# Two conditioned grouped convolutions, each followed by an expert-mixed pointwise layer

A Trainium2 kernel in raw Bass, and a series of changes to it. Each change is traced through the code, then its result is given.

The kernel takes 32 samples in pairs A and B. Each sample passes through a grouped convolution written as Toeplitz matmuls and a pointwise mix whose matrix is a softmax-weighted sum of eight experts plus a scaled identity, and then through a second such pair of layers. The float32 operands of these layers are scaled by powers of two and split into fp16 high and low parts. GPSIMD builds the mix matrices and reduces maxima across partitions, the scalar engine evacuates PSUM with scale and bias, the vector engine splits values, and the sync queue moves data. A uses `banks[0]` to `banks[3]` and B uses `banks[4]` to `banks[7]`. Hand-written semaphores, which count per sample and per bank, order the engines, with the first pair and some turns unrolled around loops over the remaining pairs.

## The inputs

The reference program's inputs, by name, type and shape:

~~~text
x: float32 [32, 128, 2048]
cond_128: float32 [32, 128]
fside_S_0: float32 [128]
L0_cond_weight: float32 [128, 32, 9]
L0_cond_c_weight: float32 [128, 128]
L1_cond_W0: float32 [128, 128]
L1_cond_b0: float32 [128]
L1_cond_W1: float32 [128, 128]
L1_cond_b1: float32 [128]
L1_cond_W2: float32 [128, 8]
L1_cond_b2: float32 [8]
L1_cond_weight: float32 [8, 128, 128, 1]
L1_cond_bias_k: float32 [8, 128]
L2_cond_weight: float32 [128, 32, 9]
L2_cond_c_weight: float32 [128, 128]
L3_cond_W0: float32 [128, 128]
L3_cond_b0: float32 [128]
L3_cond_W1: float32 [128, 128]
L3_cond_b1: float32 [128]
L3_cond_W2: float32 [128, 8]
L3_cond_b2: float32 [8]
L3_cond_weight: float32 [8, 128, 128, 1]
L3_cond_bias_k: float32 [8, 128]
~~~

## The kernel

This version passes the check below.

~~~python
from contextlib import ExitStack
import concourse.bass as bass
from concourse import mybir
F32 = mybir.dt.float32
F16 = mybir.dt.float16
I32 = mybir.dt.int32
ALU = mybir.AluOpType
ACT = mybir.ActivationFunctionType
AX = mybir.AxisListType
MAX = bass.bass_isa.ReduceOp.max
P = 128
NB = 32
L = 2048
G = 4
CG = P // G
K = 9
PH = P // CG
N = L // PH
NE = 8
REACH = 3
NS = 2
A, B = 0, 1
PAIRS = NB // NS
HALF = P // 2
FRONT, WHOLE, BACK = 0, 1, 2
MOVES = 3 * PH
MID_MOVES = 4
SPREADS = 4
HI, LO = 0, 1
PASSES = ((HI, HI), (HI, LO), (LO, HI))
EXPONENT = 0x7F800000
TOP = 2.0 ** 14
TINY = 2.0 ** -60
S_X, S_MIX0, S_CONV1, S_MIX1, S_OUT, S_MORE = 0, 1, 2, 3, 4, 5
NSC = S_MORE + G - 1
B_CONV = (0, 2)
B_MIX0 = (1, 4, 5, 6)
B_MIX1 = 3
NBIAS = NSC - 1
def small_constants():
    shapes = [("cond_t0", P, NB), ("fside0", P, 1)]
    for l in range(2):
        shapes += [(f"w0_{l}", P, P), (f"b0_{l}", P, 1), (f"w1_{l}", P, P), (f"b1_{l}", P, 1), (f"w2_{l}", P, NE),
                   (f"b2_{l}", NB, NE), (f"bias_k{l}", NE, P), (f"cw_t{l}", P, P)]
    places, at = {}, 0
    for name, rows, columns in shapes:
        places[name] = (rows, columns, at)
        at += columns
    return places, at
SMALL, SMALL_COLUMNS = small_constants()
def build(nc, t, out):
    ctx = ExitStack()
    with ctx:
        def sb(name, shape, dt=F32):
            return ctx.enter_context(nc.sbuf_tensor(name, shape, dt))
        def sem(name):
            return ctx.enter_context(nc.semaphore(name))
        eye = sb("eye_sb", [P, P])
        toep = [sb(f"toep{l}", [P, G, PH, REACH, CG]) for l in range(2)]
        conv_rows = [sb(f"conv_rows{l}", [P, CG * K]) for l in range(2)]
        experts = [sb(f"experts{l}", [P, NE, P]) for l in range(2)]
        small = sb("small", [P, SMALL_COLUMNS])
        def packed(name, l=0):
            rows, columns, at = SMALL[f"{name}{l}"]
            return small[0:rows, at:at + columns]
        cond_t, fside = packed("cond_t"), packed("fside")
        cw_t, w0, w1, w2, b0, b1, b2, bias_k = ([packed(name, l) for l in range(2)] for name in
                                                ("cw_t", "w0_", "w1_", "w2_", "b0_", "b1_", "b2_", "bias_k"))
        hid = [sb(f"hid{l}", [P, 2, NB]) for l in range(2)]
        logit = [sb(f"logit{l}", [NB, NE]) for l in range(2)]
        top = [sb(f"top{l}", [NB, 1]) for l in range(2)]
        expo = [sb(f"expo{l}", [NB, NE]) for l in range(2)]
        total = [sb(f"total{l}", [NB, 1]) for l in range(2)]
        att = [sb(f"att{l}", [NB, NE]) for l in range(2)]
        att_diag = [sb(f"att_diag{l}", [NB, NB, NE]) for l in range(2)]
        att_t = [sb(f"att_t{l}", [NE, NB]) for l in range(2)]
        ones = sb("ones", [NB, P])
        att_all = [sb(f"att_all{l}", [P, NB, NE]) for l in range(2)]
        eye_scaled = [sb(f"eye_scaled{l}", [P, P]) for l in range(2)]
        toep_high = [sb(f"toep_high{l}", [P, G, PH, REACH, CG], F16) for l in range(2)]
        toep_part = [sb(f"toep_part{l}", [P, 3, G, PH, REACH, CG], F16) for l in range(2)]
        biases = sb("biases", [P, NB, NBIAS])
        row_top = sb("row_top", [P, 2, NE])
        first_row = sb("first_row", [P, 1])
        first_row_all = sb("first_row_all", [P, 1])
        stats = sb("stats", [P, 6])
        stats_all = sb("stats_all", [P, 6])
        weight_scale = sb("weight_scale", [P, 4])
        weight_undo = sb("weight_undo", [P, 4])
        grow = sb("grow", [P, NSC])
        shift = sb("shift", [P, NSC])
        x_in = [sb(f"x_in{s}", [P, L]) for s in range(NS)]
        x_max = [sb(f"x_max{s}", [P, 1]) for s in range(NS)]
        x_seen = [sb(f"x_seen{s}", [P, 1]) for s in range(NS)]
        x_all = [sb(f"x_all{s}", [P, 1]) for s in range(NS)]
        bound = [sb(f"bound{s}", [P, NSC]) for s in range(NS)]
        power = [sb(f"power{s}", [P, NSC]) for s in range(NS)]
        scale = [sb(f"scale{s}", [P, NSC]) for s in range(NS)]
        factor = [sb(f"factor{s}", [P, 4]) for s in range(NS)]
        affine_next = [sb(f"affine_next{s}", [P, 4 + NBIAS]) for s in range(NS)]
        affine = [sb(f"affine{s}", [P, 4 + NBIAS]) for s in range(NS)]
        x_ph = [sb(f"x_ph{s}", [P, 2, PH, N], F16) for s in range(NS)]
        conv_in = [[sb(f"conv_in{l}_{s}", [P, 3, G, N + 2], F16) for s in range(NS)] for l in range(2)]
        mid_low = [sb(f"mid_low{s}", [P, G, N], F16) for s in range(NS)]
        mix_in = [sb(f"mix_in{s}", [P, 2, PH, N], F16) for s in range(NS)]
        value = [sb(f"value{s}", [P, 4, N]) for s in range(NS)]
        y_out = [sb(f"y_out{s}", [P, L]) for s in range(NS)]
        expert_rows = [y_out[l][:, 0:NE * P].rearrange("p (k i) -> p k i", i=P) for l in range(2)]
        prod = [sb(f"prod{l}", [P, NE, P]) for l in range(2)]
        mat = [sb(f"mat{l}", [P, P]) for l in range(2)]
        mat_half = [[sb(f"mat_half{l}_{s}", [P, 2, P], F16) for s in range(NS)] for l in range(2)]
        banks = [ctx.enter_context(nc.psum_tensor(f"bank{i}", [P, N], F32)) for i in range(8)]
        load_rows = [(expert_rows[0], t["expert_rows0"]), (conv_rows[1][:], t["conv_rows1"]),
                     (expert_rows[1], t["expert_rows1"])]
        load_rest = [(experts[0], t["experts0"]), (toep[1], t["toep1"]), (experts[1], t["experts1"])]
        toep_loaded = sem("toep_loaded")
        small_loaded = sem("small_loaded")
        rest_loaded = sem("rest_loaded")
        rows_loaded = sem("rows_loaded")
        scale_ready = sem("weight_scale_ready")
        toep_high_ready = [sem(f"toep_high_ready{l}") for l in range(2)]
        toep_spread = [sem(f"toep_spread{l}") for l in range(2)]
        residual_added = sem("residual_added")
        more_rows_loaded = sem("more_rows_loaded")
        REST = 16 * len(load_rest)
        x_loaded = [sem(f"x_loaded{s}") for s in range(NS)]
        x_max_ready = sem("x_max_ready")
        x_all_ready = sem("x_all_ready")
        x_scale_ready = sem("x_scale_ready")
        x_high = sem("x_high")
        x_split = sem("x_split")
        x_moved = [sem(f"x_moved{s}") for s in range(NS)]
        mid_moved = [sem(f"mid_moved{s}") for s in range(NS)]
        affine_ready = sem("affine_ready")
        product = [sem(f"product{k}") for k in range(4)]
        valued = [sem(f"valued{k}") for k in range(3)]
        split = [sem(f"split{k}") for k in range(3)]
        y_ready = sem("y_ready")
        y_stored = [sem(f"y_stored{s}") for s in range(NS)]
        mat_ready = [sem(f"mat_ready{l}") for l in range(2)]
        pool_step = sem("pool_step")
        dve_step = sem("dve_step")
        ones_ready = sem("ones_ready")
        borders_zero = sem("borders_zero")
        first_row_ready = sem("first_row_ready")
        first_row_reduced = sem("first_row_reduced")
        toep_ready = sem("toep_ready")
        stats_ready = sem("stats_ready")
        stats_reduced = sem("stats_reduced")
        att_all_ready = sem("att_all_ready")
        router_product = sem("router_product")
        router_hidden = sem("router_hidden")
        logit_ready = sem("logit_ready")
        exp_ready = sem("exp_ready")
        att_ready = sem("att_ready")
        att_t_ready = sem("att_t_ready")
        spread_product = sem("spread_product")
        conv_bias_product = sem("conv_bias_product")
        mix_bias_product = sem("mix_bias_product")
        def sample(i, s):
            return i * NS + s
        def repeats(i):
            return not isinstance(i, int) or i > 0
        def layer_input(k, s, half, q):
            if k != 1:
                return mix_in[s][:, half, q, :]
            return conv_in[1][s][:, WHOLE, q, 1:N + 1] if half == HI else mid_low[s][:, q, :]
        def spread_toep(queue, l):
            queue.wait_ge(toep_high_ready[l], 1)
            for kind, row in ((FRONT, 0), (BACK, HALF)):
                for to in (0, HALF):
                    queue.dma_start(toep_part[l][to:to + HALF, kind], toep_high[l][row:row + HALF]
                                    ).then_inc(toep_spread[l], 16)
        block = ctx.enter_context(nc.Block())
        @block.sync
        def _(sp):
            def load_x(b, s):
                sp.dma_start(x_in[s][:], t["x"][bass.ds(b, 1), :, :].rearrange("b (g i) l -> (b i) g l", i=CG)
                             ).then_inc(x_loaded[s], 16)
            def move_x(i, s):
                def move(half, p, kind, row):
                    sp.dma_start(conv_in[0][s][row:row + CG, kind, :, 1:N + 1], x_ph[s][:, half, p, :]
                                 ).then_inc(x_moved[s], 16)
                sp.wait_ge(x_high, sample(i, s) + 1)
                for p in range(PH):
                    move(HI, p, WHOLE, CG * p)
                    move(HI, p, FRONT if CG * p < HALF else BACK, CG * p)
                sp.wait_ge(x_split, sample(i, s) + 1)
                for p in range(PH):
                    move(LO, p, FRONT if CG * p < HALF else BACK, (CG * p + HALF) % P)
            def move_mid(i, s):
                whole = conv_in[1][s][:, WHOLE, :, 1:N + 1]
                sp.wait_ge(split[1], PH * (sample(i, s) + 1))
                for kind, high, low in ((FRONT, 0, HALF), (BACK, HALF, 0)):
                    dst = conv_in[1][s][:, kind, :, 1:N + 1]
                    sp.dma_start(dst[high:high + HALF], whole[high:high + HALF]).then_inc(mid_moved[s], 16)
                    sp.dma_start(dst[low:low + HALF], mid_low[s][high:high + HALF]).then_inc(mid_moved[s], 16)
            def store(i, s):
                b = sample(i, s)
                sp.wait_ge(y_ready, PH * (b + 1))
                sp.dma_start(out[bass.ds(b, 1), :, :].rearrange("b c l -> (b c) l"), y_out[s][:]
                             ).then_inc(y_stored[s], 16)
            sp.dma_start(conv_rows[0][:], t["conv_rows0"]).then_inc(rows_loaded, 16)
            load_x(0, A)
            sp.dma_start(eye[:], t["eye"]).then_inc(toep_loaded, 16)
            sp.dma_start(toep[0][:], t["toep0"]).then_inc(toep_loaded, 16)
            sp.dma_start(small[:], t["small"]).then_inc(small_loaded, 16)
            load_x(1, B)
            move_x(0, A)
            for dst, src in load_rows:
                sp.dma_start(dst, src).then_inc(more_rows_loaded, 16)
            move_x(0, B)
            for dst, src in load_rest:
                sp.dma_start(dst[:], src).then_inc(rest_loaded, 16)
            for s in (A, B):
                load_x(sample(1, s), s)
            spread_toep(sp, 1)
            def turn(i, last, load):
                move_mid(i, A)
                if not repeats(i):
                    move_x(1, A)
                    load_x(sample(2, A), A)
                    move_mid(0, B)
                    move_x(1, B)
                    load_x(sample(2, B), B)
                    store(0, A)
                    return
                store(i - 1, B)
                if not last:
                    for s in (A, B):
                        move_x(i + 1, s)
                        if load:
                            load_x(sample(i + 2, s), s)
                move_mid(i, B)
                store(i, A)
            turn(0, False, True)
            turn(1, False, True)
            with sp.Fori(2, PAIRS - 2) as i:
                turn(i, False, True)
            turn(PAIRS - 2, False, False)
            turn(PAIRS - 1, True, False)
            store(PAIRS - 1, B)
            for s in range(NS):
                sp.wait_ge(y_stored[s], 16 * PAIRS)
        @block.gpsimd
        def _(pool):
            SUMS = 5
            def all_reduce(i, s):
                b = sample(i, s)
                pool.wait_ge(x_max_ready, b + 1)
                nc.gpsimd.tensor_tensor(x_seen[s][:], x_max[s][:], x_max[s][:], ALU.add)
                nc.gpsimd.partition_all_reduce(x_all[s][:], x_max[s][:], P, MAX).then_inc(x_all_ready, 1)
            def mix_matrix(l, i, s, place):
                b = sample(i, s)
                done = place * SUMS
                if s or repeats(i):
                    pool.wait_ge(mat_ready[l], b)
                weight = att_all[l][:, bass.ds(b, 1), :].rearrange("p b k -> p (b k)").unsqueeze(2).broadcast_to([P, NE, P])
                nc.gpsimd.tensor_tensor(prod[l][:], experts[l][:], weight, ALU.mult).then_inc(pool_step, 1)
                half, n = NE // 2, 1
                while half:
                    pool.wait_ge(pool_step, done + n)
                    nc.gpsimd.tensor_tensor(prod[l][:, 0:half, :], prod[l][:, 0:half, :],
                                            prod[l][:, half:2 * half, :], ALU.add).then_inc(pool_step, 1)
                    half, n = half // 2, n + 1
                if repeats(i):
                    pool.wait_ge(product[2 * l + 1], PH * (b - NS + 1))
                pool.wait_ge(pool_step, done + n)
                nc.gpsimd.tensor_tensor(mat_half[l][s][:, HI, :], prod[l][:, 0, :], eye_scaled[l][:], ALU.add)
                nc.gpsimd.tensor_tensor(mat[l][:], prod[l][:, 0, :], eye_scaled[l][:], ALU.add).then_inc(pool_step, 1)
                pool.wait_ge(pool_step, done + n + 1)
                nc.gpsimd.tensor_tensor(mat_half[l][s][:, LO, :], mat[l][:], mat_half[l][s][:, HI, :], ALU.subtract
                                        ).then_inc(mat_ready[l], 1)
            nc.gpsimd.memset(ones[:], 1.0).then_inc(ones_ready, 1)
            pool.wait_ge(first_row_ready, 1)
            nc.gpsimd.partition_all_reduce(first_row_all[:], first_row[:], P, MAX).then_inc(first_row_reduced, 1)
            all_reduce(0, A)
            spread_toep(pool, 0)
            all_reduce(0, B)
            pool.wait_ge(stats_ready, 1)
            nc.gpsimd.partition_all_reduce(stats_all[:], stats[:], P, MAX).then_inc(stats_reduced, 1)
            pool.wait_ge(att_all_ready, 1)
            pool.wait_ge(rest_loaded, REST)
            mix_matrix(0, 0, A, 0)
            mix_matrix(0, 0, B, 1)
            mix_matrix(1, 0, A, 2)
            def turn(i):
                for s in (A, B):
                    all_reduce(i, s)
                for n, (l, j, s) in enumerate(((0, i, A), (1, i - 1, B), (0, i, B), (1, i, A))):
                    mix_matrix(l, j, s, 4 * i - 1 + n)
            turn(1)
            with pool.Fori(2, PAIRS) as i:
                turn(i)
            mix_matrix(1, PAIRS - 1, B, 4 * PAIRS - 1)
        @block.scalar
        def _(act):
            def high_x(i, s):
                b = sample(i, s)
                act.wait_ge(x_scale_ready, b + 1)
                if repeats(i):
                    act.wait_ge(x_moved[s], 16 * MOVES * i)
                nc.scalar.activation(x_ph[s][:, HI, :, :], x_in[s][:].rearrange("c (n p) -> c p n", p=PH),
                                     ACT.Identity, scale=scale[s][:, S_X:S_X + 1]).then_inc(x_high, 1)
            def evacuate(k, i, s, qs=range(4)):
                b = sample(i, s)
                for q in qs:
                    act.wait_ge(product[k], 4 * b + q + 1)
                    if k < 3:
                        dst, done = value[s][:, q, :], valued[k]
                    else:
                        dst, done = y_out[s][:].rearrange("c (n p) -> c p n", p=PH)[:, q, :], y_ready
                    col = 4 + (B_CONV[0], B_MIX0[q], B_CONV[1], B_MIX1)[k]
                    nc.scalar.activation(dst, banks[4 * s + q][:], ACT.Identity, bias=affine[s][:, col:col + 1],
                                         scale=affine[s][:, k:k + 1]).then_inc(done, 1)
            high_x(0, 0)
            act.wait_ge(small_loaded, 16)
            for l in range(2):
                act.wait_ge(router_product, l + 1)
                nc.scalar.activation(hid[l][:, 0, :], banks[4 + l][:, 0:NB], ACT.Gelu, bias=b0[l]).then_inc(router_hidden, 1)
            for l in range(2):
                act.wait_ge(router_product, l + 3)
                nc.scalar.activation(hid[l][:, 1, :], banks[4 + l][:, NB:2 * NB], ACT.Gelu, bias=b1[l]).then_inc(router_hidden, 1)
            for l in range(2):
                act.wait_ge(logit_ready, l + 1)
                nc.scalar.activation(expo[l][:], logit[l][:], ACT.Exp, accum_out=total[l][:]).then_inc(exp_ready, 1)
            high_x(0, 1)
            def output(i, s):
                if repeats(i):
                    act.wait_ge(y_stored[s], 16 * i)
                evacuate(3, i, s)
            def high_toep(l):
                act.wait_ge(scale_ready, 1)
                act.wait_ge(residual_added, 1)
                nc.scalar.activation(toep_high[l][:].rearrange("p g q m c -> p (g q m c)"),
                                     toep[l][:].rearrange("p g q m c -> p (g q m c)"), ACT.Identity,
                                     scale=weight_scale[:, 2 * l:2 * l + 1]).then_inc(toep_high_ready[l], 1)
            act.wait_ge(affine_ready, 1)
            evacuate(0, 0, A)
            act.wait_ge(affine_ready, 2)
            evacuate(0, 0, B, (0, 1))
            high_toep(1)
            evacuate(1, 0, A)
            evacuate(0, 0, B, (2, 3))
            high_x(1, A)
            evacuate(1, 0, B)
            evacuate(2, 0, A, (0,))
            high_x(1, B)
            evacuate(2, 0, A, (1, 2, 3))
            output(0, A)
            def turn(i, last):
                act.wait_ge(affine_ready, sample(i, A) + 1)
                evacuate(0, i, A)
                evacuate(2, i - 1, B)
                evacuate(1, i, A)
                output(i - 1, B)
                act.wait_ge(affine_ready, sample(i, B) + 1)
                evacuate(0, i, B, (0,))
                if not last:
                    high_x(i + 1, A)
                evacuate(0, i, B, (1, 2, 3))
                evacuate(2, i, A, (0,))
                if not last:
                    high_x(i + 1, B)
                    evacuate(2, i, A, (1, 2, 3))
                    evacuate(1, i, B)
                else:
                    evacuate(2, i, A, (1,))
                    evacuate(1, i, B)
                    evacuate(2, i, A, (2, 3))
                output(i, A)
            turn(1, False)
            with act.Fori(2, PAIRS - 1) as i:
                turn(i, False)
            turn(PAIRS - 1, True)
            evacuate(2, PAIRS - 1, B)
            output(PAIRS - 1, B)
        @block.vector
        def _(dve):
            before, made = [0], [0]
            PER_TURN = 3 * NS * 4 + NS * 2 + NS * 5
            def step(ins, turn=1):
                made[0] += 1
                ins.then_inc(dve_step, 1)
                dve.wait_ge(dve_step, before[0] + made[0] + PER_TURN * (turn - 1))
            def largest_x(i, s):
                dve.wait_ge(x_loaded[s], 16 * (i + 1))
                nc.vector.tensor_reduce(x_max[s][:], x_in[s][:], AX.X, ALU.max, apply_absolute_value=True
                                        ).then_inc(x_max_ready, 1)
            def scale_x(i, s, turn):
                dve.wait_ge(x_all_ready, sample(i, s) + 1)
                step(nc.vector.tensor_scalar(bound[s][:, S_X:S_X + 1], x_all[s][:], 1 / TOP, TINY, ALU.mult, ALU.max), turn)
                step(nc.vector.tensor_scalar(power[s][:, S_X:S_X + 1].bitcast(I32), bound[s][:, S_X:S_X + 1].bitcast(I32),
                                             EXPONENT, None, ALU.bitwise_and), turn)
                nc.vector.reciprocal(scale[s][:, S_X:S_X + 1], power[s][:, S_X:S_X + 1]).then_inc(x_scale_ready, 1)
            def low_x(i, s):
                dve.wait_ge(x_high, sample(i, s) + 1)
                nc.vector.scalar_tensor_tensor(x_ph[s][:, LO, :, :], x_in[s][:].rearrange("c (n p) -> c p n", p=PH),
                                               scale[s][:, S_X:S_X + 1], x_ph[s][:, HI, :, :], ALU.mult, ALU.subtract
                                               ).then_inc(x_split, 1)
            def scale_values(i, s, turn):
                b = sample(i, s)
                rest = slice(S_X + 1, NSC)
                step(nc.vector.scalar_tensor_tensor(bound[s][:, rest], grow[:, rest], bound[s][:, S_X:S_X + 1],
                                                    shift[:, rest], ALU.mult, ALU.add), turn)
                step(nc.vector.tensor_scalar(power[s][:, rest].bitcast(I32), bound[s][:, rest].bitcast(I32), EXPONENT,
                                             None, ALU.bitwise_and), turn)
                step(nc.vector.reciprocal(scale[s][:, rest], power[s][:, rest]), turn)
                step(nc.vector.tensor_tensor(factor[s][:], power[s][:, 0:4], weight_undo[:], ALU.mult), turn)
                nc.vector.tensor_tensor(affine_next[s][:, 0:4], scale[s][:, 1:5], factor[s][:], ALU.mult)
                step(nc.vector.tensor_tensor(affine_next[s][:, 4:4 + NBIAS], scale[s][:, rest],
                                             biases[:, bass.ds(b, 1), :].rearrange("p b c -> p (b c)"), ALU.mult), turn)
            def halve(k, i, s, turn, qs=range(4)):
                b = sample(i, s)
                for q in qs:
                    dve.wait_ge(valued[k], 4 * b + q + 1)
                    step(nc.vector.tensor_copy(layer_input(k, s, HI, q), value[s][:, q, :]), turn)
                    nc.vector.tensor_tensor(layer_input(k, s, LO, q), value[s][:, q, :],
                                            layer_input(k, s, HI, q), ALU.subtract).then_inc(split[k], 1)
            def flat_toep(a):
                return a.rearrange("p g q m c -> p (g q m c)")
            def high_toep(l):
                ins = nc.vector.tensor_scalar(flat_toep(toep_high[l][:]), flat_toep(toep[l][:]),
                                              weight_scale[:, 2 * l:2 * l + 1], None, ALU.mult)
                ins.then_inc(toep_high_ready[l], 1)
            def low_toep(l):
                dve.wait_ge(toep_high_ready[l], 1)
                nc.vector.scalar_tensor_tensor(flat_toep(toep_part[l][:, WHOLE]), flat_toep(toep[l][:]),
                                               weight_scale[:, 2 * l:2 * l + 1], flat_toep(toep_high[l][:]), ALU.mult,
                                               ALU.subtract).then_inc(toep_ready, 1)
            def add_residual(l):
                for g in range(G):
                    own = toep[l][:, g, :, 1, :]
                    ins = nc.vector.tensor_tensor(own, own, eye[:].rearrange("p (q i) -> p q i", q=PH), ALU.add)
                if l == 0:
                    step(ins)
                else:
                    ins.then_inc(residual_added, 1)
            for l in range(2):
                for s in range(NS):
                    nc.vector.memset(conv_in[l][s][:, :, :, 0:1], 0.0)
                    last = nc.vector.memset(conv_in[l][s][:, :, :, N + 1:N + 2], 0.0)
            last.then_inc(borders_zero, 1)
            dve.wait_ge(rows_loaded, 16)
            nc.vector.tensor_reduce(first_row[:], conv_rows[0][:], AX.X, ALU.add, apply_absolute_value=True
                                    ).then_inc(first_row_ready, 1)
            largest_x(0, 0)
            dve.wait_ge(first_row_reduced, 1)
            step(nc.vector.tensor_scalar(first_row_all[:], first_row_all[:], 1.0, None, ALU.add))
            step(nc.vector.tensor_scalar(weight_undo[:, 0:1], first_row_all[:], 1 / TOP, None, ALU.mult))
            step(nc.vector.tensor_scalar(weight_undo[:, 0:1].bitcast(I32), weight_undo[:, 0:1].bitcast(I32), EXPONENT,
                                         None, ALU.bitwise_and))
            step(nc.vector.reciprocal(weight_scale[:, 0:1], weight_undo[:, 0:1]))
            scale_x(0, 0, 1)
            dve.wait_ge(toep_loaded, 32)
            add_residual(0)
            high_toep(0)
            low_x(0, 0)
            low_toep(0)
            dve.wait_ge(small_loaded, 16)
            for l in range(2):
                dve.wait_ge(router_product, l + 5)
                step(nc.vector.tensor_tensor(logit[l][:], banks[4 + l][0:NB, 128:128 + NE], b2[l], ALU.add))
                step(nc.vector.tensor_reduce(top[l][:], logit[l][:], AX.X, ALU.max))
                nc.vector.tensor_scalar(logit[l][:], logit[l][:], top[l][:], None, ALU.subtract).then_inc(logit_ready, 1)
            largest_x(0, B)
            for l in range(2):
                dve.wait_ge(exp_ready, l + 1)
                step(nc.vector.reciprocal(total[l][:], total[l][:]))
                step(nc.vector.tensor_scalar(att[l][:], expo[l][:], total[l][:], None, ALU.mult))
                nc.vector.tensor_tensor(att_diag[l][:], eye[0:NB, 0:NB].unsqueeze(2).broadcast_to([NB, NB, NE]),
                                        att[l][:].unsqueeze(1).broadcast_to([NB, NB, NE]), ALU.mult).then_inc(att_ready, 1)
            scale_x(0, B, 1)
            for l in range(2):
                dve.wait_ge(spread_product, l + 1)
                nc.vector.tensor_copy(att_t[l][:], banks[4 + l][0:NE, 160:160 + NB]).then_inc(att_t_ready, 1)
            low_x(0, B)
            dve.wait_ge(more_rows_loaded, 16 * len(load_rows))
            for l in range(2):
                ins = nc.vector.tensor_reduce(row_top[:, l, :], expert_rows[l], AX.X, ALU.add,
                                              apply_absolute_value=True)
            step(ins)
            for l in range(2):
                nc.vector.tensor_reduce(stats[:, 2 * l:2 * l + 1], row_top[:, l, :], AX.X, ALU.max)
            nc.vector.tensor_reduce(stats[:, 1:2], conv_rows[1][:], AX.X, ALU.add, apply_absolute_value=True)
            dve.wait_ge(conv_bias_product, 1)
            for l in range(2):
                nc.vector.tensor_scalar(biases[:, :, B_CONV[l]], banks[6][:, NB * l:NB * (l + 1)], fside, None, ALU.add)
            dve.wait_ge(mix_bias_product, 1)
            for h in range(G):
                nc.vector.tensor_copy(biases[:, :, B_MIX0[h]], banks[7][:, NB * h:NB * (h + 1)])
            step(nc.vector.tensor_copy(biases[:, :, B_MIX1], banks[7][:, G * NB:(G + 1) * NB]))
            for col, b in ((3, B_CONV[0]), (5, B_CONV[1])):
                nc.vector.tensor_reduce(stats[:, col:col + 1], biases[:, :, b], AX.X, ALU.max, apply_absolute_value=True)
            nc.vector.tensor_reduce(stats[:, 4:5], banks[7][:, 0:G * NB], AX.X, ALU.max, apply_absolute_value=True
                                    ).then_inc(stats_ready, 1)
            dve.wait_ge(stats_reduced, 1)
            nc.vector.tensor_scalar(stats_all[:, 3:6], stats_all[:, 3:6], 1 / TOP, None, ALU.mult)
            step(nc.vector.tensor_scalar(stats_all[:, 0:3], stats_all[:, 0:3], 1.0, None, ALU.add))
            step(nc.vector.tensor_scalar(weight_undo[:, 1:4], stats_all[:, 0:3], 1 / TOP, None, ALU.mult))
            step(nc.vector.tensor_scalar(weight_undo[:, 1:4].bitcast(I32), weight_undo[:, 1:4].bitcast(I32), EXPONENT,
                                         None, ALU.bitwise_and))
            step(nc.vector.reciprocal(weight_scale[:, 1:4], weight_undo[:, 1:4]))
            nc.vector.drain().then_inc(scale_ready, 1)
            for l in range(2):
                by = weight_scale[:, 2 * l + 1:2 * l + 2]
                nc.vector.tensor_scalar(eye_scaled[l][:], eye[:], by, None, ALU.mult)
                last = nc.vector.tensor_scalar(att_all[l][:], banks[4 + l][:, 256:512].rearrange("p (b k) -> p b k", k=NE),
                                               by, None, ALU.mult)
            last.then_inc(att_all_ready, 1)
            row0, row1, row2 = first_row_all[:], stats_all[:, 0:1], stats_all[:, 1:2]
            more = slice(S_MORE, NSC)
            nc.vector.memset(grow[:, S_OUT:S_OUT + 1], 0.0)
            nc.vector.memset(shift[:, S_OUT:S_OUT + 1], 1.0)
            nc.vector.tensor_copy(grow[:, S_MIX0:S_MIX0 + 1], row0)
            nc.vector.tensor_copy(shift[:, S_MIX0:S_MIX0 + 1], stats_all[:, 3:4])
            nc.vector.tensor_tensor(grow[:, S_CONV1:S_CONV1 + 1], row0, row1, ALU.mult)
            step(nc.vector.tensor_scalar(shift[:, S_CONV1:S_CONV1 + 1], stats_all[:, 3:4], row1, stats_all[:, 4:5],
                                         ALU.mult, ALU.add))
            nc.vector.tensor_tensor(grow[:, S_MIX1:S_MIX1 + 1], grow[:, S_CONV1:S_CONV1 + 1], row2, ALU.mult)
            nc.vector.tensor_scalar(shift[:, S_MIX1:S_MIX1 + 1], shift[:, S_CONV1:S_CONV1 + 1], row2, stats_all[:, 5:6],
                                    ALU.mult, ALU.add)
            for a in (grow, shift):
                last = nc.vector.tensor_copy(a[:, more], a[:, S_CONV1:S_CONV1 + 1].broadcast_to([P, G - 1]))
            step(last)
            def next_affine(i, s):
                if repeats(i):
                    dve.wait_ge(y_ready, PH * (sample(i, s) - 1))
                nc.vector.tensor_copy(affine[s][:], affine_next[s][:]).then_inc(affine_ready, 1)
            scale_values(0, A, 1)
            next_affine(0, A)
            scale_values(0, B, 1)
            next_affine(0, B)
            halve(0, 0, A, 1)
            dve.wait_ge(rest_loaded, REST)
            add_residual(1)
            halve(0, 0, B, 1, (0, 1))
            low_toep(1)
            halve(1, 0, A, 1)
            largest_x(1, A)
            halve(0, 0, B, 1, (2, 3))
            scale_x(1, A, 1)
            low_x(1, A)
            halve(1, 0, B, 1)
            scale_values(1, A, 1)
            largest_x(1, B)
            scale_x(1, B, 1)
            halve(2, 0, A, 1, (0,))
            low_x(1, B)
            halve(2, 0, A, 1, (1, 2, 3))
            scale_values(1, B, 1)
            before[0], made[0] = made[0], 0
            def turn(i, last):
                made[0] = 0
                next_affine(i, A)
                halve(0, i, A, i, (0,))
                if not last:
                    largest_x(i + 1, A)
                halve(0, i, A, i, (1, 2, 3))
                halve(2, i - 1, B, i, (0,))
                if not last:
                    largest_x(i + 1, B)
                halve(2, i - 1, B, i, (1, 2, 3))
                halve(1, i, A, i)
                if not last:
                    scale_x(i + 1, A, i)
                next_affine(i, B)
                halve(0, i, B, i, (0,))
                if not last:
                    low_x(i + 1, A)
                halve(0, i, B, i, (1,))
                if not last:
                    scale_values(i + 1, A, i)
                halve(0, i, B, i, (2, 3))
                if not last:
                    scale_x(i + 1, B, i)
                halve(2, i, A, i, (0,))
                if not last:
                    low_x(i + 1, B)
                    halve(2, i, A, i, (1, 2, 3))
                    halve(1, i, B, i)
                    scale_values(i + 1, B, i)
                    assert made[0] == PER_TURN
                else:
                    halve(2, i, A, i, (1,))
                    halve(1, i, B, i)
                    halve(2, i, A, i, (2, 3))
            turn(1, False)
            with dve.Fori(2, PAIRS - 1) as i:
                turn(i, False)
            turn(PAIRS - 1, True)
            halve(2, PAIRS - 1, B, PAIRS - 1)
        @block.tensor
        def _(pe):
            def conv_bank(l, s, q):
                bank = banks[4 * s + q]
                used = []
                for m in range(REACH):
                    for kind, phases in ((FRONT, range(0, PH // 2)), (WHOLE, range(PH)), (BACK, range(PH // 2, PH))):
                        if any(0 <= PH * (m - 1) + p - q + K // 2 < K for p in phases):
                            used.append((m, kind))
                for n, (m, kind) in enumerate(used):
                    for g in range(G):
                        last = nc.tensor.matmul(bank[CG * g:CG * (g + 1), :], toep_part[l][:, kind, g, q, m, :],
                                                conv_in[l][s][:, kind, g, m:m + N], start=n == 0,
                                                stop=n == len(used) - 1, tile_position=(0, CG * g))
                last.then_inc(product[2 * l], 1)
            def conv(l, i, s, qs=range(PH)):
                b = sample(i, s)
                if l == 0:
                    pe.wait_ge(x_moved[s], 16 * MOVES * (i + 1))
                else:
                    pe.wait_ge(mid_moved[s], 16 * MID_MOVES * (i + 1))
                for q in qs:
                    if l == 0 and repeats(i):
                        pe.wait_ge(y_ready, 4 * (b - NS) + q + 1)
                    conv_bank(l, s, q)
            def mix(l, i, s):
                b = sample(i, s)
                pe.wait_ge(mat_ready[l], b + 1)
                pe.wait_ge(split[2 * l], 4 * (b + 1))
                for h in range(G):
                    bank = banks[4 * s + h]
                    for n, (w, x) in enumerate(PASSES):
                        flags = dict(start=n == 0, stop=n == len(PASSES) - 1)
                        if l == 0:
                            for p in range(PH):
                                last = nc.tensor.matmul(bank[CG * p:CG * (p + 1), :],
                                                        mat_half[0][s][:, w, CG * h:CG * (h + 1)],
                                                        mix_in[s][:, x, p, :], tile_position=(0, CG * p), **flags)
                        else:
                            last = nc.tensor.matmul(bank[:], mat_half[1][s][:, w, :], mix_in[s][:, x, h, :], **flags)
                    last.then_inc(product[2 * l + 1], 1)
            pe.wait_ge(small_loaded, 16)
            for l in range(2):
                nc.tensor.matmul(banks[4 + l][:, 0:NB], w0[l], cond_t, start=True, stop=True).then_inc(router_product, 1)
            for l in range(2):
                last = nc.tensor.matmul(banks[6][:, NB * l:NB * (l + 1)], cw_t[l], cond_t, start=True, stop=True)
            last.then_inc(conv_bias_product, 1)
            for l in range(2):
                pe.wait_ge(router_hidden, l + 1)
                nc.tensor.matmul(banks[4 + l][:, NB:2 * NB], w1[l], hid[l][:, 0, :], start=True, stop=True
                                 ).then_inc(router_product, 1)
            for l in range(2):
                pe.wait_ge(router_hidden, l + 3)
                nc.tensor.matmul(banks[4 + l][0:NB, 128:128 + NE], hid[l][:, 1, :], w2[l], start=True, stop=True
                                 ).then_inc(router_product, 1)
            pe.wait_ge(toep_loaded, 32)
            pe.wait_ge(ones_ready, 1)
            for l in range(2):
                pe.wait_ge(att_ready, l + 1)
                nc.tensor.matmul(banks[4 + l][0:NE, 160:160 + NB], att[l][:], eye[0:NB, 0:NB], start=True, stop=True)
                nc.tensor.matmul(banks[4 + l][:, 256:512], ones[:], att_diag[l][:].rearrange("p b k -> p (b k)"),
                                 start=True, stop=True).then_inc(spread_product, 1)
            pe.wait_ge(borders_zero, 1)
            pe.wait_ge(toep_spread[0], 16 * SPREADS)
            pe.wait_ge(toep_ready, 1)
            conv(0, 0, A, (0,))
            pe.wait_ge(att_t_ready, 2)
            for h in range(G):
                for p in range(PH):
                    nc.tensor.matmul(banks[7][CG * p:CG * (p + 1), NB * h:NB * (h + 1)],
                                     bias_k[0][:, CG * h:CG * (h + 1)], att_t[0][:], start=True, stop=True,
                                     tile_position=(0, CG * p))
            nc.tensor.matmul(banks[7][:, G * NB:(G + 1) * NB], bias_k[1], att_t[1][:], start=True, stop=True
                             ).then_inc(mix_bias_product, 1)
            conv(0, 0, A, (1, 2, 3))
            pe.wait_ge(att_all_ready, 1)
            conv(0, 0, B, (0, 1))
            mix(0, 0, A)
            conv(0, 0, B, (2, 3))
            mix(0, 0, B)
            pe.wait_ge(toep_spread[1], 16 * SPREADS)
            pe.wait_ge(toep_ready, 2)
            conv(1, 0, A)
            mix(1, 0, A)
            def turn(i, last=False):
                conv(0, i, A)
                conv(1, i - 1, B)
                mix(0, i, A)
                mix(1, i - 1, B)
                conv(0, i, B)
                if not last:
                    conv(1, i, A)
                    mix(0, i, B)
                else:
                    conv(1, i, A, (0, 1))
                    mix(0, i, B)
                    conv(1, i, A, (2, 3))
                mix(1, i, A)
            turn(1)
            with pe.Fori(2, PAIRS - 1) as i:
                turn(i)
            turn(PAIRS - 1, last=True)
            conv(1, PAIRS - 1, B)
            mix(1, PAIRS - 1, B)
def toeplitz(w):
    import numpy as np
    t = np.zeros((PH, CG, G, PH, REACH, CG), w.dtype)
    by_group = w.reshape(G, CG, CG, K)
    for p in range(PH):
        for q in range(PH):
            for m in range(REACH):
                tap = PH * (m - 1) + p - q + K // 2
                if 0 <= tap < K:
                    t[p, :, :, q, m, :] = by_group[:, :, :, tap].transpose(2, 0, 1)
    return t.reshape(P, G, PH, REACH, CG)
def kernel(**inputs):
    import numpy as np
    import concourse.bacc as bacc
    from concourse.bass_utils import run_bass_kernel_spmd
    a = {k: np.asarray(v) for k, v in inputs.items()}
    lay = {"x": a["x"], "eye": np.eye(P, dtype=np.float32)}
    small = {"cond_t0": a["cond_128"].T, "fside0": a["fside_S_0"].reshape(P, 1)}
    for l in range(2):
        conv, mix = f"L{2 * l}_cond_", f"L{2 * l + 1}_cond_"
        lay[f"toep{l}"] = toeplitz(a[conv + "weight"])
        lay[f"conv_rows{l}"] = a[conv + "weight"].reshape(P, CG * K)
        lay[f"experts{l}"] = a[mix + "weight"][..., 0].transpose(2, 0, 1)
        lay[f"expert_rows{l}"] = a[mix + "weight"][..., 0].transpose(1, 0, 2)
        small[f"cw_t{l}"] = a[conv + "c_weight"].T
        small[f"w0_{l}"], small[f"w1_{l}"], small[f"w2_{l}"] = a[mix + "W0"], a[mix + "W1"], a[mix + "W2"]
        small[f"b0_{l}"], small[f"b1_{l}"] = a[mix + "b0"].reshape(P, 1), a[mix + "b1"].reshape(P, 1)
        small[f"b2_{l}"] = np.broadcast_to(a[mix + "b2"], (NB, NE))
        small[f"bias_k{l}"] = a[mix + "bias_k"]
    lay["small"] = np.zeros((P, SMALL_COLUMNS), np.float32)
    for name, (rows, columns, at) in SMALL.items():
        lay["small"][:rows, at:at + columns] = small[name]
    lay = {k: np.ascontiguousarray(v) for k, v in lay.items()}
    nc = bacc.Bacc("TRN2", target_bir_lowering=False, num_devices=1)
    t = {k: nc.dram_tensor(f"in_{k}", v.shape, mybir.dt.from_np(v.dtype), kind="ExternalInput").ap()
         for k, v in lay.items()}
    out = nc.dram_tensor("out", (NB, P, L), F32, kind="ExternalOutput").ap()
    build(nc, t, out)
    r = run_bass_kernel_spmd(nc, [{f"in_{k}": v for k, v in lay.items()}], core_ids=[0])
    return r.results[0]["out"]
~~~

## The check

Each version is built for the chip and then run in the instruction-level simulator with its race detector on. The run must end, and the outputs must be finite and agree with the reference within bounds. A version can fail by a data race (a PSUM bank conflict among them), a semaphore race, a deadlock, NaN or inf, wrong values, a read of memory that it has not written, or a refusal by the build. The simulator fills memory that was never written with NaN and refuses most reads of bytes that still belong to an earlier tile.

## Change 1, to the kernel above

~~~diff
--- before.py
+++ after.py
@@ -112,17 +112,16 @@
         banks = [ctx.enter_context(nc.psum_tensor(f"bank{i}", [P, N], F32)) for i in range(8)]
         load_rows = [(expert_rows[0], t["expert_rows0"]), (conv_rows[1][:], t["conv_rows1"]),
                      (expert_rows[1], t["expert_rows1"])]
-        load_rest = [(experts[0], t["experts0"]), (toep[1], t["toep1"]), (experts[1], t["experts1"])]
         toep_loaded = sem("toep_loaded")
         small_loaded = sem("small_loaded")
-        rest_loaded = sem("rest_loaded")
+        toep1_loaded = sem("toep1_loaded")
+        experts_loaded = [sem(f"experts_loaded{l}") for l in range(2)]
         rows_loaded = sem("rows_loaded")
         scale_ready = sem("weight_scale_ready")
         toep_high_ready = [sem(f"toep_high_ready{l}") for l in range(2)]
         toep_spread = [sem(f"toep_spread{l}") for l in range(2)]
         residual_added = sem("residual_added")
         more_rows_loaded = sem("more_rows_loaded")
-        REST = 16 * len(load_rest)
         x_loaded = [sem(f"x_loaded{s}") for s in range(NS)]
         x_max_ready = sem("x_max_ready")
         x_all_ready = sem("x_all_ready")
@@ -209,9 +208,10 @@
             move_x(0, A)
             for dst, src in load_rows:
                 sp.dma_start(dst, src).then_inc(more_rows_loaded, 16)
+            sp.dma_start(experts[0][:], t["experts0"]).then_inc(experts_loaded[0], 16)
             move_x(0, B)
-            for dst, src in load_rest:
-                sp.dma_start(dst[:], src).then_inc(rest_loaded, 16)
+            sp.dma_start(toep[1][:], t["toep1"]).then_inc(toep1_loaded, 16)
+            sp.dma_start(experts[1][:], t["experts1"]).then_inc(experts_loaded[1], 16)
             for s in (A, B):
                 load_x(sample(1, s), s)
             spread_toep(sp, 1)
@@ -280,9 +280,10 @@
             pool.wait_ge(stats_ready, 1)
             nc.gpsimd.partition_all_reduce(stats_all[:], stats[:], P, MAX).then_inc(stats_reduced, 1)
             pool.wait_ge(att_all_ready, 1)
-            pool.wait_ge(rest_loaded, REST)
+            pool.wait_ge(experts_loaded[0], 16)
             mix_matrix(0, 0, A, 0)
             mix_matrix(0, 0, B, 1)
+            pool.wait_ge(experts_loaded[1], 16)
             mix_matrix(1, 0, A, 2)
             def turn(i):
                 for s in (A, B):
@@ -532,22 +533,23 @@
             scale_values(0, B, 1)
             next_affine(0, B)
             halve(0, 0, A, 1)
-            dve.wait_ge(rest_loaded, REST)
+            dve.wait_ge(toep1_loaded, 16)
             add_residual(1)
             halve(0, 0, B, 1, (0, 1))
             low_toep(1)
             halve(1, 0, A, 1)
+            halve(0, 0, B, 1, (2, 3))
             largest_x(1, A)
-            halve(0, 0, B, 1, (2, 3))
+            largest_x(1, B)
             scale_x(1, A, 1)
+            scale_x(1, B, 1)
             low_x(1, A)
             halve(1, 0, B, 1)
+            halve(2, 0, A, 1, (0,))
             scale_values(1, A, 1)
-            largest_x(1, B)
-            scale_x(1, B, 1)
-            halve(2, 0, A, 1, (0,))
+            halve(2, 0, A, 1, (1,))
             low_x(1, B)
-            halve(2, 0, A, 1, (1, 2, 3))
+            halve(2, 0, A, 1, (2, 3))
             scale_values(1, B, 1)
             before[0], made[0] = made[0], 0
             def turn(i, last):
~~~

The change splits `rest_loaded` into `toep1_loaded` and `experts_loaded`, issues the `experts[0]` load before `move_x(0, B)`, and reorders the vector engine's first-pair calls. Two things are to be checked: whether every reader of `experts[0]`, `experts[1]` and `toep[1]` waits for its own load, and whether `largest_x(1, B)` and `scale_x(1, B, 1)` at their earlier place overwrite only values already consumed and close no wait cycle.

`experts[l]` is read by one line, `nc.gpsimd.tensor_tensor(prod[l][:], experts[l][:], weight, ALU.mult)`. `pool.wait_ge(experts_loaded[0], 16)` stands before the first layer-0 call and `pool.wait_ge(experts_loaded[1], 16)` before `mix_matrix(1, 0, A, 2)`; each semaphore counts one DMA of 16. `toep[1]` is first touched by `add_residual(1)`, behind `toep1_loaded` at 16. `high_toep(1)` waits for `residual_added` and `low_toep(1)` for `toep_high_ready[1]`, so every reader has its load.

`scale_x(1, B, 1)` rewrites column `S_X` of `bound[B]`, `power[B]` and `scale[B]`. Their earlier readers outside `scale_x` are `scale_values(0, B, 1)` and `low_x(0, B)`, already past on the vector engine, and `high_x(0, 1)`, whose `x_high` of 2 `low_x(0, B)` awaited. `x_max[B]` was consumed when `x_all_ready` reached 2.

`largest_x(1, B)` raises `x_max_ready` to 4 before `scale_x` asks `x_all_ready` for 3 and 4. GPSIMD supplies both at the head of `turn(1)`, ahead of any wait on `product`. `x_scale_ready` 4 releases `high_x(1, B)`, which precedes the evacuation that `halve(2, 0, A, 1, (1,))` needs, so no circle closes.

Verdict: it passes the check.

Result: the version passed the check.

## Change 2, to the kernel above

~~~diff
--- before.py
+++ after.py
@@ -483,6 +483,17 @@
             for l in range(2):
                 nc.vector.tensor_reduce(stats[:, 2 * l:2 * l + 1], row_top[:, l, :], AX.X, ALU.max)
             nc.vector.tensor_reduce(stats[:, 1:2], conv_rows[1][:], AX.X, ALU.add, apply_absolute_value=True)
+            for l in range(2):
+                dve.wait_ge(exp_ready, l + 1)
+                step(nc.vector.reciprocal(total[l][:], total[l][:]))
+                step(nc.vector.tensor_scalar(att[l][:], expo[l][:], total[l][:], None, ALU.mult))
+                nc.vector.tensor_tensor(att_diag[l][:], eye[0:NB, 0:NB].unsqueeze(2).broadcast_to([NB, NB, NE]),
+                                        att[l][:].unsqueeze(1).broadcast_to([NB, NB, NE]), ALU.mult).then_inc(att_ready, 1)
+            for l in range(2):
+                dve.wait_ge(spread_product, l + 1)
+                nc.vector.tensor_copy(att_t[l][:], banks[4 + l][0:NE, 160:160 + NB]).then_inc(att_t_ready, 1)
+            largest_x(0, 1)
+            scale_x(0, 1, 1)
             dve.wait_ge(conv_bias_product, 1)
             for l in range(2):
                 nc.vector.tensor_scalar(biases[:, :, B_CONV[l]], banks[6][:, NB * l:NB * (l + 1)], fside, None, ALU.add)
@@ -531,18 +542,18 @@
             next_affine(0, A)
             scale_values(0, B, 1)
             next_affine(0, B)
-            halve(0, 0, A, 1)
+            low_x(0, B)
             dve.wait_ge(rest_loaded, REST)
             add_residual(1)
-            halve(0, 0, B, 1, (0, 1))
+            halve(0, 0, A, 1)
             low_toep(1)
+            halve(0, 0, B, 1)
+            largest_x(1, A)
             halve(1, 0, A, 1)
-            largest_x(1, A)
-            halve(0, 0, B, 1, (2, 3))
             scale_x(1, A, 1)
             low_x(1, A)
+            scale_values(1, A, 1)
             halve(1, 0, B, 1)
-            scale_values(1, A, 1)
             largest_x(1, B)
             scale_x(1, B, 1)
             halve(2, 0, A, 1, (0,))
~~~

The change inserts softmax, `att_t`, `largest_x(0, 1)` and `scale_x(0, 1, 1)` code after the first `stats` reductions, inserts `low_x(0, B)` after `next_affine(0, B)`, and reorders first-pair vector calls. Two things are to be checked: whether `total[l]` holds the sum of exponentials whenever its reciprocal is taken, and whether `x_max_ready`, `x_scale_ready` and `x_split` rise once per sample.

The scalar engine's `ACT.Exp` writes the sum into `total[l]` and raises `exp_ready`, which ends at 2. The existing softmax block already replaces `total[l]` by its reciprocal. In the inserted block both waits are met at once, so the second reciprocal restores the sum and `att[l]` becomes `expo` times the sum. The tensor engine's only reads of `att` and `att_diag` ended by `spread_product` 2, awaited in the first `att_t` loop, so the tensor engine never reads these wrong contents.

The inserted `att_t` copies come next. `att_t_ready` is already 2, so the tensor engine is free to run the sixteen `bias_k[0]` matmuls that read `att_t[0]`. The new copy into `att_t[0]` waits only for `spread_product` at 1, already met; `mix_bias_product` is awaited further down. Nothing orders this write after those reads.

`x_max_ready`, `x_scale_ready` and `x_split` each rise three times in the first pair, and 3 is the count that sample 2 waits for. Those lines follow the copies on the vector queue, so the race on `att_t[0]` is met first.

Verdict: it fails with a data race.

Result: the version failed with a data race.

~~~text
RaceCondition: Single-core race (core 0)
WRITE(att_t0) without proper synchronization with prior op READ(att_t0) which is PE instruction #60, but this WRITE is only synchronized with PE instructions through #12.
Prior Instruction I-1949 :  PE Matmult out=[dt.float32@bank7_set+49248:[[512, 32], [1, 32]]] in=[dt.float32@att_t0_set:[[32, 8], [1, 32]], dt.float32@small_set+403:[[1093, 8], [1, 32]]] start_tensor_calc=True stop_tensor_calc=True tile_size=(32, 32) tile_position=(0, 96) 
Current Instruction I-1115 : DVE TensorCopy wait:S[spread_product]>=1 out=[dt.float32@att_t0_set:[[32, 8], [1, 32]]] in=[dt.float32@bank4_set+160:[[512, 8], [1, 32]]]  update:S[att_t_ready]++1
~~~

## Change 3, on top of change 1

~~~diff
--- before.py
+++ after.py
@@ -613,7 +613,7 @@
                     pe.wait_ge(x_moved[s], 16 * MOVES * (i + 1))
                 else:
                     pe.wait_ge(mid_moved[s], 16 * MID_MOVES * (i + 1))
-                for q in qs:
+                for q in range(PH):
                     if l == 0 and repeats(i):
                         pe.wait_ge(y_ready, 4 * (b - NS) + q + 1)
                     conv_bank(l, s, q)
@@ -654,10 +654,6 @@
                 nc.tensor.matmul(banks[4 + l][0:NE, 160:160 + NB], att[l][:], eye[0:NB, 0:NB], start=True, stop=True)
                 nc.tensor.matmul(banks[4 + l][:, 256:512], ones[:], att_diag[l][:].rearrange("p b k -> p (b k)"),
                                  start=True, stop=True).then_inc(spread_product, 1)
-            pe.wait_ge(borders_zero, 1)
-            pe.wait_ge(toep_spread[0], 16 * SPREADS)
-            pe.wait_ge(toep_ready, 1)
-            conv(0, 0, A, (0,))
             pe.wait_ge(att_t_ready, 2)
             for h in range(G):
                 for p in range(PH):
~~~

The change makes `conv` loop over `range(PH)` instead of `qs`, and removes the early `conv(0, 0, A, (0,))` with the three waits before it. Two things are to be checked: whether the first `conv` is ordered after the writes of `toep_part[0]` and the zeroed borders of `conv_in`, and whether `product[0]` rises by exactly four per sample across all callers of `conv`.

`conv` for layer 0 waits only for `x_moved[s]`, and for `y_ready` when `repeats(i)`. The removed lines held the only waits for `borders_zero`, `toep_spread[0]` and `toep_ready` at 1. The first convolution is now `conv(0, 0, A, (1, 2, 3))`, behind `att_t_ready` at 2. The border memsets and `low_toep(0)` stand before the `att_t` copies in VectorE's strict FIFO, so that wait covers them.

The FRONT and BACK parts of `toep_part[0]` are written by four DMAs of `spread_toep(pool, 0)`, which raise `toep_spread[0]` to 64. The Trainium skill's page "DMA: Bandwidth & Descriptors" makes the full completion count the proof that data has landed. No engine awaits that count, and the first matmul of bank 0 reads `toep_part[0]` at `FRONT`. That read is unordered against the DMA writes.

With `range(PH)`, A raises `product[0]` by 4, but `conv(0, 0, B, (0, 1))` and `conv(0, 0, B, (2, 3))` raise it by 4 each, so B counts 8. This second fault lies later in the tensor engine's order, so the race on `toep_part[0]` is met first.

Verdict: it fails with a data race.

Result: the version failed with a data race.

~~~text
RaceCondition: Single-core race (core 0)
READ(toep_part0) without proper synchronization with prior op WRITE(toep_part0) that updates toep_spread0 to 16, but this READ only waited on toep_spread0 >= 0. The prior op is SDMA packets on SWDGE queue 0 (qPoolDynamic) engines 0,1,2,3,4,5,6,7,8,9,10,11,12,13,14,15 (#0 on engine 0).
Prior Instruction I-355 :  PL DMACopy wait:S[toep_high_ready0]>=1 out=[dt.float16@toep_part0_set:[[4608, 64], [1, 1536]]] in=[dt.float16@toep_high0_set:[[1536, 64], [1, 1536]]] queue=qPoolDynamic mode=Copy oob_is_err=True cce_op=AluOpType.bypass single_packet=False ant_dge_precooked=False  update:S[toep_spread0]+=16
[cut]
~~~

## Change 4, to the kernel above

~~~diff
--- before.py
+++ after.py
@@ -652,10 +652,6 @@
                 nc.tensor.matmul(banks[4 + l][0:NE, 160:160 + NB], att[l][:], eye[0:NB, 0:NB], start=True, stop=True)
                 nc.tensor.matmul(banks[4 + l][:, 256:512], ones[:], att_diag[l][:].rearrange("p b k -> p (b k)"),
                                  start=True, stop=True).then_inc(spread_product, 1)
-            pe.wait_ge(borders_zero, 1)
-            pe.wait_ge(toep_spread[0], 16 * SPREADS)
-            pe.wait_ge(toep_ready, 1)
-            conv(0, 0, A, (0,))
             pe.wait_ge(att_t_ready, 2)
             for h in range(G):
                 for p in range(PH):
@@ -664,11 +660,13 @@
                                      tile_position=(0, CG * p))
             nc.tensor.matmul(banks[7][:, G * NB:(G + 1) * NB], bias_k[1], att_t[1][:], start=True, stop=True
                              ).then_inc(mix_bias_product, 1)
-            conv(0, 0, A, (1, 2, 3))
+            pe.wait_ge(borders_zero, 1)
+            pe.wait_ge(toep_spread[0], 16 * SPREADS)
+            pe.wait_ge(toep_ready, 1)
+            conv(0, 0, A)
             pe.wait_ge(att_all_ready, 1)
-            conv(0, 0, B, (0, 1))
+            conv(0, 0, B)
             mix(0, 0, A)
-            conv(0, 0, B, (2, 3))
             mix(0, 0, B)
             pe.wait_ge(toep_spread[1], 16 * SPREADS)
             pe.wait_ge(toep_ready, 2)
~~~

The change moves the first convolution of A, with its three waits, behind the mix-bias matmuls, and runs all of `conv(0, 0, B)` before `mix(0, 0, A)`. Two things are to be checked: whether the vector engine's last reads of `banks[4]` to `banks[7]` precede `conv(0, 0, B)`, and whether the new tensor order closes no wait cycle with the scalar engine's `evacuate` order.

`conv(0, 0, B)` writes `banks[4]` to `banks[7]`, and `pe.wait_ge(att_all_ready, 1)` stands directly before it. The vector engine raises `att_all_ready` on its last read of `banks[5]`. The logit adds and `att_t` copies, the bias reads of `banks[6]` and `banks[7]`, the `stats[:, 4:5]` reduction and the read of `banks[4]` all stand earlier in its queue, which the Trainium skill's page "PSUM — Partial Sum Buffer" calls strict FIFO. Every such read is over before the overwrite.

`conv(0, 0, A)` waits for `borders_zero`, `toep_spread[0]` and `toep_ready`, none of which needs a convolution. `conv(0, 0, B)` further needs `x_moved[B]` at 192, which rests on `high_x(0, 1)` and `low_x(0, B)`, both ahead of any evacuation.

So `product[0]` reaches 8 without waiting for `evacuate`. `mix(0, 0, A)` needs `split[0]` at 4, from `halve(0, 0, A, 1)`; its products feed `evacuate(1, 0, A)`. Then `evacuate(0, 0, B, (2, 3))` and the matching `halve` bring `split[0]` to 8 for `mix(0, 0, B)`. Each wait looks only backward.

Verdict: it passes the check.

Result: the version passed the check.

## Change 5, on top of change 1

~~~diff
--- before.py
+++ after.py
@@ -666,34 +666,30 @@
                                      tile_position=(0, CG * p))
             nc.tensor.matmul(banks[7][:, G * NB:(G + 1) * NB], bias_k[1], att_t[1][:], start=True, stop=True
                              ).then_inc(mix_bias_product, 1)
-            conv(0, 0, A, (1, 2, 3))
+            pe.wait_ge(borders_zero, 1)
+            pe.wait_ge(toep_spread[0], 16 * SPREADS)
+            pe.wait_ge(toep_ready, 1)
+            conv(0, 0, A)
             pe.wait_ge(att_all_ready, 1)
-            conv(0, 0, B, (0, 1))
+            conv(0, 0, B)
             mix(0, 0, A)
-            conv(0, 0, B, (2, 3))
             mix(0, 0, B)
             pe.wait_ge(toep_spread[1], 16 * SPREADS)
             pe.wait_ge(toep_ready, 2)
             conv(1, 0, A)
             mix(1, 0, A)
-            def turn(i, last=False):
+            def turn(i):
                 conv(0, i, A)
                 conv(1, i - 1, B)
                 mix(0, i, A)
                 mix(1, i - 1, B)
                 conv(0, i, B)
-                if not last:
-                    conv(1, i, A)
-                    mix(0, i, B)
-                else:
-                    conv(1, i, A, (0, 1))
-                    mix(0, i, B)
-                    conv(1, i, A, (2, 3))
+                conv(1, i, A)
+                mix(0, i, B)
                 mix(1, i, A)
             turn(1)
-            with pe.Fori(2, PAIRS - 1) as i:
+            with pe.Fori(2, PAIRS) as i:
                 turn(i)
-            turn(PAIRS - 1, last=True)
             conv(1, PAIRS - 1, B)
             mix(1, PAIRS - 1, B)
 def toeplitz(w):
~~~

The change issues `conv(0, 0, A)` and `conv(0, 0, B)` whole after the mix-bias matmuls, and folds the tensor engine's last `turn` into its `Fori` loop. Two things are to be checked: whether `product[0]` rises by exactly `PH` for the first sample of A, and whether the last pair's `conv(1, i, A)` and `mix(0, i, B)` order suits the last `turn` of the scalar and vector engines.

`conv_bank` ends with `last.then_inc(product[2 * l], 1)`. The line `conv(0, 0, A, (0,))` before the mix-bias matmuls is untouched: it fills `banks[0]` and raises `product[0]` to 1. The new `conv(0, 0, A)` runs q 0 to 3 and adds 4, so sample A raises `product[0]` by 5 where `PH` is 4.

`evacuate(0, 0, A)` reads `banks[0]` once `affine_ready` and `product[0]` are 1. `affine_ready` reaches back to `mix_bias_product`, and `product[0]` is already 1 from the early call. The second pass over `banks[0]` follows the mix-bias matmuls; its waits were all met by the early call, and the `y_ready` wait is skipped because `repeats(0)` is false. Nothing orders that write against the scalar engine's read. The Trainium skill's page "PSUM — Partial Sum Buffer" states that two engines on one bank and quadrant collide without arbitration.

In the last pair `conv(1, i, A)` uses `banks[0]` to `banks[3]`, and `mix(0, i, B)` uses the other four and needs `split[0]` from halvings ahead of any `halve(2, i, A, i, ...)`. That order closes no circle, but the conflict on `banks[0]` stands.

Verdict: it fails with a data race.

Result: the version failed with a data race.

~~~text
PsumBankConflict: PSUM bank conflict (core 0): Activation READ(bank0) and the earlier PE WRITE(bank0) both use PSUM bank 0, partitions 0-31, and nothing orders them: the earlier instruction is PE instruction #90 and engine Activation is only synchronized with PE instructions through #61. Two engines may not access one 2048-byte PSUM bank within the same 32-partition quadrant at the same time, reads included and whether or not their bytes overlap (here partitions 0-31 on PE and 0-127 on Activation): the bank is one single-ported RAM per partition and the hardware does not arbitrate. On trn2 the NEFF runs to completion and NRT reports TRAINIUM_NC_ERROR_TYPE_PSUM_COLLISION (NRT_EXEC_COMPLETED_WITH_ERR, code 1004), a colliding read can return corrupted data and a colliding Activation or DVE write is mostly dropped; measured for every pairing of a PE write, an Activation read or write and a DVE read or write in one block, clean across quadrants and across banks. Order the two with a semaphore wait, or put them on different banks. (neuron-cc's scheduler fences such pairs, in a pass concourse does not run; Tile serializes the accesses to each PSUM bank.)
[cut]
~~~
